# Grid LSTM block, landmark attention with convolution, and a sequential recurrent layer

A Trainium2 kernel in Tile, and a series of changes to it. Each change is traced through the code, then its result is given.

The kernel runs a two-dimensional LSTM over a 64 by 64 grid, a landmark attention layer and a feed-forward recurrence for 16 images, passing `t1`, `t2` and `wx` through DRAM. In `recurrence`, each image's 4096 tokens are cut into 128 chunks of `L` = 32, and eight groups of two images advance all their chunks together for `STEPS` = 44 steps, of which `WARM` = 12 are warm-up. Up to four groups overlap: `product` runs on PE, `state` on DVE and the scalar engine, `turn` adds the transposed states to an `rc_tt` tile loaded from `t2` and stores it, and `check` compares warm-up states with true ones. `tc.manual_schedule` lists PE, DVE, Activation and Pool, so their work keeps the written order, while the loads and stores on `nc.sync` wait for tile slots and data. If the comparison exceeds `AGREE`, `in_order` recomputes the recurrence token by token.

## The inputs

The reference program's inputs, by name, type and shape:

~~~text
x: float32 [16, 64, 64, 128]
L0_conv_wf0: float32 [128, 128]
L0_conv_uf0: float32 [128, 128]
L0_conv_bf0: float32 [128]
L0_conv_wf1: float32 [128, 128]
L0_conv_uf1: float32 [128, 128]
L0_conv_bf1: float32 [128]
L0_conv_wi: float32 [128, 128]
L0_conv_ui: float32 [128, 128]
L0_conv_bi: float32 [128]
L0_conv_wo: float32 [128, 128]
L0_conv_uo: float32 [128, 128]
L0_conv_bo: float32 [128]
L0_conv_wc: float32 [128, 128]
L0_conv_uc: float32 [128, 128]
L0_conv_bc: float32 [128]
L1_attn_gamma: float32 [128]
L1_attn_beta: float32 [128]
L1_attn_w_qkv: float32 [128, 384]
L1_attn_w_out: float32 [128, 128]
L1_attn_b_out: float32 [128]
L1_attn_conv_w: float32 [8, 1, 33, 1]
L1_ffn_W: float32 [128, 128]
L1_ffn_V: float32 [128, 128]
L1_ffn_gamma: float32 [128]
L1_ffn_beta: float32 [128]
~~~

## The kernel

This version passes the check below. Parts that the changes do not touch are left out, as marked.

~~~python
from contextlib import ExitStack
import concourse.bass as bass
import concourse.tile as tile
from concourse import bass_isa, mybir
from concourse.masks import make_identity
from concourse._compat import with_exitstack
F32 = mybir.dt.float32
AF = mybir.ActivationFunctionType
ALU = mybir.AluOpType
AX = mybir.AxisListType
PSUM = bass.MemoryType.PSUM
DRAM = bass.MemoryType.DRAM
P = 128
EPS = 1e-5
def inv_std(nc, pool, out, var, mhalf, tag):
    p, n = var.shape
    ve = pool.tile([P, n], F32, tag=f"{tag}_ve", name=f"{tag}_ve")
    nc.gpsimd.tensor_scalar(ve[:p], var, EPS, None, ALU.add)
    nc.gpsimd.tensor_tensor(out, ve[:p], mhalf[:p, :n], ALU.pow)
def group_stats(nc, tc, x, ident, mhalf, gmean, grstd):
    B, D0, D1, F = x.shape
    N = D0 * D1
    K = N // P
    GS = 4
    with ExitStack() as ctx:
        cp = ctx.enter_context(tc.tile_pool(name="gs_c", bufs=1))
        ld = ctx.enter_context(tc.tile_pool(name="gs_ld", bufs=3))
        sp = ctx.enter_context(tc.tile_pool(name="gs_s", bufs=2))
        ps = ctx.enter_context(tc.tile_pool(name="gs_ps", bufs=4, space=PSUM))
        ps1 = ctx.enter_context(tc.tile_pool(name="gs_ps1", bufs=1, space=PSUM))
        avg = cp.tile([P, P], F32, name="gs_avg")
# ... lines 32 to 37 left out
        mv = cp.tile([P, B, 2], F32, name="gs_mv")
        for b in range(B):
            xb = ld.tile([P, K, F], F32, tag="xb", name="gs_xb")
            nc.sync.dma_start(out=xb, in_=x[b].rearrange("i j f -> (i j) f").rearrange("(p k) f -> p k f", k=K))
            st = sp.tile([P, K // 4, 6], F32, tag="st", name="gs_st")
            for q in range(K // 4):
                tp = ps.tile([P, 4, P], F32, tag="tp", name="gs_tp")
# ... lines 45 to 48 left out
        mean = cp.tile([P, B], F32, name="gs_mean")
        nc.vector.tensor_copy(mean, mv[:, :, 0])
        mg = ps1.tile([P, B], F32, tag="mg", name="gs_mg")
        nc.tensor.matmul(mg, avg, mean, start=True, stop=True)
        nc.vector.tensor_copy(gmean, mg)
        dev = cp.tile([P, B], F32, name="gs_dev")
# ... lines 55 to 57 left out
        vg = ps1.tile([P, B], F32, tag="vg", name="gs_vg")
        nc.tensor.matmul(vg, avg, dev, start=True, stop=True)
        var = cp.tile([P, B], F32, name="gs_var")
        nc.vector.tensor_copy(var, vg)
        inv_std(nc, cp, grstd, var, mhalf, "gs")
def lstm_grid(nc, tc, x, w, u, bias, ident, mhalf, gmean, grstd, t1, acc):
    B, D0, D1, F = x.shape
    S = 2
    HB = B // S
    T = P // HB
    NC = D0 * HB
    KT = NC // P
    AHEAD = 5
    xv = x.rearrange("b i j f -> (i j) b f")
    tv = t1.rearrange("b n f -> n b f")
    with ExitStack() as ctx:
        cp = ctx.enter_context(tc.tile_pool(name="ls_c", bufs=1))
        ld = ctx.enter_context(tc.tile_pool(name="ls_ld", bufs=AHEAD + 4))
        wk = ctx.enter_context(tc.tile_pool(name="ls_wk", bufs=2))
        sm = ctx.enter_context(tc.tile_pool(name="ls_sm", bufs=4))
        ps_z = ctx.enter_context(tc.tile_pool(name="ls_psz", bufs=5, space=PSUM))
        ps_t = ctx.enter_context(tc.tile_pool(name="ls_pst", bufs=1, space=PSUM))
        wt, ut, bt = [], [], []
        for g in range(5):
            a = cp.tile([P, P], F32, name=f"ls_w{g}")
            nc.sync.dma_start(out=a, in_=w[g])
            wt.append(a)
            a = cp.tile([P, P], F32, name=f"ls_u{g}")
            nc.sync.dma_start(out=a, in_=u[g])
            ut.append(a)
            a = cp.tile([P, 1], F32, name=f"ls_b{g}")
            nc.sync.dma_start(out=a, in_=bias[g].rearrange("(p o) -> p o", o=1))
            bt.append(a)
        hs = [cp.tile([P, S, D0 + 1, HB], F32, name=f"ls_h{k}") for k in range(2)]
        cs = [cp.tile([P, S, D0 + 1, HB], F32, name=f"ls_cell{k}") for k in range(2)]
        for a in (*hs, *cs, acc):
            nc.vector.memset(a, 0.0)
        rows = [cp.tile([P, KT, 2 * F + 4], F32, name=f"ls_tt{k}") for k in range(7)]
# ... lines 96 to 99 left out
        def unit(t, d, s0, s1):
# ... lines 101 to 111 left out
            v.parts += [(runs[-1][2] * HB, whole, len(runs))] if whole < len(runs) else []
            def part(a, first):
                return a[:, s0:s1, first : first + v.n].rearrange("p s c b -> p s (c b)")
            hp, hn = hs[(d + 1) % 2], hs[d % 2]
# ... lines 116 to 121 left out
        def view(v, a):
            return a[:, : v.cols].rearrange("p (s x) -> p s x", s=v.ns)
        def span(v, s, i, c):
            return slice((s - v.s0) * v.len + (i - v.lo) * HB, (s - v.s0) * v.len + (i - v.lo + c) * HB)
        def at(v, s, i, c):
            r = v.d + (D1 - 1) * i
            return slice(r, r + (D1 - 1) * (c - 1) + 1, D1 - 1), slice(s * HB, s * HB + HB)
        def norm(v, a):
            return a[:, v.s0 * HB : v.s1 * HB].rearrange("p (s b) -> p s b", b=HB)[:, :, None, :].to_broadcast([P, v.ns, v.n, HB])
        def load(v):
            v.xt = ld.tile([P, KT, F], F32, tag="xt", name="ls_xt")
            for k, s, i, c in v.tiles:
                nc.sync.dma_start(out=v.xt[: c * HB, k, :], in_=xv[at(v, s, i, c)])
        def enter(v):
            xp = ps_t.tile([P, NC], F32, tag="xp", name="ls_xp")
            for k, s, i, c in v.tiles:
                q = c * HB
                nc.tensor.transpose(xp[:, span(v, s, i, c)], v.xt[:q, k, :], ident[:q, :q])
            v.xn = wk.tile([P, NC], F32, tag="xn", name="ls_xn", bufs=4)[:, : v.cols]
            a = v.xn.rearrange("p (s c b) -> p s c b", s=v.ns, b=HB)
            nc.vector.tensor_tensor(
                a, xp[:, : v.cols].rearrange("p (s c b) -> p s c b", s=v.ns, b=HB), norm(v, gmean), ALU.subtract
            )
            nc.gpsimd.tensor_tensor(a, a, norm(v, grstd), ALU.mult)
        def add_states(v):
            v.hsum = view(v, wk.tile([P, NC], F32, tag="hsum", name="ls_hsum"))
            nc.vector.tensor_add(v.hsum, v.hu, v.hl)
        def gate_x(v, g):
            v.z[g] = ps_z.tile([P, NC], F32, tag="z", name="ls_z")
            nc.tensor.matmul(v.z[g][:, : v.cols], wt[g], v.xn, start=True, stop=False)
        def gate_h(v, g):
            hin = (v.hu, v.hl)[g] if g < 2 else v.hsum
            nc.tensor.matmul(view(v, v.z[g]), ut[g], hin, start=False, stop=True)
            a = wk.tile([P, NC], F32, tag=f"g{g}", name=f"ls_g{g}", bufs=3)
            nc.scalar.activation(a[:, : v.cols], v.z[g][:, : v.cols], AF.Tanh if g == 4 else AF.Sigmoid, bias=bt[g])
            v.a[g] = view(v, a)
        def turn(v):
            hq = ps_t.tile([P, KT, P], F32, tag="hq", name="ls_hq")
            for k, s, i, c in v.tiles:
                q = c * HB
                j = (i - v.lo) * HB
                nc.tensor.transpose(hq[:q, k, :], v.ho[:, s - v.s0, j : j + q], ident)
            for q, k0, k1 in v.parts:
                nc.vector.tensor_add(v.tt[:q, k0:k1, 0:F], hq[:q, k0:k1, :], v.xt[:q, k0:k1, :])
        def measure(v):
            for k, s, i, c in v.tiles:
                q = c * HB
                st = sm.tile([P, 6], F32, tag="st", name="ls_st")
                nc.vector.bn_stats(st[:q], v.tt[:q, k, 0:F])
                nc.vector.bn_aggr(v.tt[:q, k, F : F + 2], st[:q])
        def factors(v):
            k = len(v.tiles)
            mean, var = v.tt[:, 0:k, F], v.tt[:, 0:k, F + 1]
            ve = sm.tile([P, 2, KT], F32, tag="ve", name="ls_ve")
# ... lines 176 to 179 left out
            v.nb = sm.tile([P, KT], F32, tag="nb", name="ls_nb")
            nc.gpsimd.tensor_tensor(v.nb[:, :k], mean, v.tt[:, 0:k, F + 3], ALU.mult)
            nc.gpsimd.tensor_scalar(v.nb[:, :k], v.nb[:, :k], -1.0, None, ALU.mult)
        def normalise(v):
            for k, s, i, c in v.tiles:
                q = c * HB
                nc.scalar.activation(
                    v.tt[:q, k, F + 4 :], v.tt[:q, k, 0:F], AF.Identity, bias=v.nb[:q, k : k + 1],
                    scale=v.tt[:q, k, F + 3 : F + 4],
                )
        def store(v):
            for k, s, i, c in v.tiles:
                nc.sync.dma_start(out=tv[at(v, s, i, c)], in_=v.tt[: c * HB, k, :])
        def collect(v):
            yq = ps_t.tile([P, NC], F32, tag="yq", name="ls_yq")
            for k, s, i, c in v.tiles:
                q = c * HB
                nc.tensor.transpose(yq[:, span(v, s, i, c)], v.tt[:q, k, F + 4 :], ident[:q, :q])
            ar = acc[:, v.lo : v.hi, v.s0 * HB : v.s1 * HB].rearrange("p c (s b) -> p s c b", b=HB)
            nc.vector.tensor_add(ar, ar, yq[:, : v.cols].rearrange("p (s c b) -> p s c b", s=v.ns, b=HB))
# ... lines 200 to 209 left out
        def get(t):
            return units[t] if 0 <= t < len(units) else None
# ... lines 212 to 258 left out
def column(nc, pool, vec, name):
    a = pool.tile([P, 1], F32, name=name)
    nc.sync.dma_start(out=a, in_=vec.rearrange("(p o) -> p o", o=1))
    return a
def head_mask(nc, pool, heads):
    mask = pool.tile([P, heads], F32, name="head_mask")
    nc.gpsimd.memset(mask, 1.0)
    dh = P // heads
    for base, sign in ((0, 1), (dh - 1, -1)):
        nc.gpsimd.affine_select(
            out=mask, in_=mask, compare_op=ALU.is_ge, fill=0.0, base=base,
            pattern=[[-dh * sign, heads]], channel_multiplier=sign,
        )
    return mask
def by_head(nc, pool, src, mask, name, bufs=None):
    heads, m = mask.shape[1], src.shape[1]
    a = pool.tile([P, heads, m], F32, tag=name, name=name, bufs=bufs)
    nc.gpsimd.tensor_tensor(
        a, src[:, None, :].to_broadcast([P, heads, m]), mask[:, :, None].to_broadcast([P, heads, m]), ALU.mult
    )
    return a
def landmarks(nc, tc, acc, gamma, beta, wqkv, mask, ident, ql, kl, pinvT):
    B, M = ql.shape[1:]
    H = mask.shape[1]
    NP = H // 2
    ITERS = 6
    GI = 2
    NG = B // GI
    GROUP = 4
    halves = [slice(0, M), slice(M, P)]
    with ExitStack() as ctx:
        cp = ctx.enter_context(tc.tile_pool(name="lm_c", bufs=1))
        wk = ctx.enter_context(tc.tile_pool(name="lm_wk", bufs=GROUP))
        ps = ctx.enter_context(tc.tile_pool(name="lm_ps", bufs=8, space=PSUM))
        def bank():
            return ps.tile([P, GI * NP, M], F32, tag="bank", name="lm_bank")
        def work(tag):
            return wk.tile([P, GI * NP, M], F32, tag=tag, name=f"lm_{tag}")
        gm = cp.tile([P, 1], F32, name="lm_gm")
        nc.vector.tensor_scalar(gm, gamma, 1.0 / M, None, ALU.mult)
        xl = cp.tile([P, M, B], F32, name="lm_xl")
        nc.vector.tensor_scalar(xl, acc, gm, beta, ALU.mult, ALU.add)
        step = 512 // B
        for w, (dst, scale) in enumerate(((ql, 0.25), (kl, 1.0))):
            for i in range(0, M, step):
                p = ps.tile([P, step, B], F32, tag="bank", name="lm_bank")
                nc.tensor.matmul(p, wqkv[:, w * P : (w + 1) * P], xl[:, i : i + step, :], start=True, stop=True)
                nc.scalar.activation(dst[:, :, i : i + step].rearrange("p b i -> p i b"), p, AF.Copy, scale=scale)
        eye = cp.tile([P, M], F32, name="lm_eye")
        nc.vector.tensor_add(eye, ident[:, 0:M], ident[:, M:P])
        eyes = []
        for v in (7.0, 15.0, 13.0):
            t = cp.tile([P, GI * NP, M], F32, name=f"lm_eye{int(v)}")
            nc.vector.tensor_scalar(t, eye[:, None, :].to_broadcast([P, GI * NP, M]), v, None, ALU.mult)
            eyes.append(t)
        def each(f):
            for m in range(GI * NP):
                for r in halves:
                    f(m, r)
        def turned(a):
            p = bank()
            each(lambda m, r: nc.tensor.matmul(p[r, m, :], a[r, m, :], eye[r, :], start=True, stop=True))
            return p
        def products(lhsT, rhs):
            p = bank()
            each(lambda m, r: nc.tensor.matmul(p[r, m, :], lhsT[r, m, :], rhs[r, m, :], start=True, stop=True))
            return p
        X = cp.tile([P, NG, GI * NP, M], F32, name="lm_x")
        XT = cp.tile([P, NG, GI * NP, M], F32, name="lm_xt")
        sums = cp.tile([P, 2, NG, GI * NP], F32, name="lm_sums")
        for k in range(NG):
# ... lines 330 to 335 left out
            mx = wk.tile([P, GI * NP], F32, tag="mx", name="lm_mx")
# ... lines 337 to 346 left out
        top = cp.tile([P, 2], F32, name="lm_top")
        nc.vector.tensor_reduce(top, sums.rearrange("p s b n -> p s (b n)"), AX.X, ALU.max)
        nc.gpsimd.partition_all_reduce(top, top, P, bass_isa.ReduceOp.max)
        z_scale = cp.tile([P, 1], F32, name="lm_zscale")
        nc.vector.tensor_mul(z_scale, top[:, 0:1], top[:, 1:2])
        nc.vector.reciprocal(z_scale, z_scale)
        def eye_minus(i, p, tag):
            a = work(tag)
            nc.vector.scalar_tensor_tensor(
                a.rearrange("p n m -> p (n m)"), p.rearrange("p n m -> p (n m)"), -1.0,
                eyes[i].rearrange("p n m -> p (n m)"), ALU.mult, ALU.add,
            )
            return a
        for k0 in range(0, NG, GROUP):
            ks = range(k0, min(k0 + GROUP, NG))
            z, zT = {}, {}
            for k in ks:
# ... lines 364 to 366 left out
            for it in range(ITERS):
# ... lines 368 to 381 left out
                for k in ks:
                    if it + 1 < ITERS:
                        t = turned(zT[k])
                        z[k] = work("z")
                        nc.vector.tensor_copy(z[k], t)
                    else:
                        for g in range(GI):
                            nc.sync.dma_start(
                                out=pinvT[k * GI + g],
                                in_=zT[k][:, g * NP : (g + 1) * NP, :].rearrange("p n m -> p (n m)"),
                            )
def conv_bands(nc, tc, conv_w, dram, ident, bands, edges):
    H, _, KS, _ = conv_w.shape
    E = edges.shape[2]
    row = H * 3 * P
    with ExitStack() as ctx:
        sp = ctx.enter_context(tc.tile_pool(name="cb_s", bufs=1))
        ps = ctx.enter_context(tc.tile_pool(name="cb_ps", bufs=2, space=PSUM))
        flat = dram.tile([P * (row + 1)], F32, name="cb_flat")
        zero = sp.tile([P, row + 1], F32, name="cb_zero")
        nc.vector.memset(zero, 0.0)
        nc.sync.dma_start(out=flat.rearrange("(m c) -> m c", m=P), in_=zero)
        first = P - KS // 2
        nc.sync.dma_start(
            out=flat.rearrange("(m c) -> m c", m=P)[:, :row].rearrange("m (h c) -> m h c", h=H)[:, :, first : first + KS],
            in_=conv_w.rearrange("h a k c -> (a c) h k").to_broadcast([P, H, KS]),
        )
        tm = sp.tile([P, H, 3, P], F32, name="cb_tm")
        nc.sync.dma_start(out=tm.rearrange("m h s p -> m (h s p)"), in_=flat[: P * row].rearrange("(m c) -> m c", m=P))
        for h in range(H):
            t = ps.tile([P, 3, P], F32, tag="t", name="cb_t")
# ... lines 413 to 417 left out
def attention(nc, tc, t1, gamma, beta, wqkv, w_out, b_out, conv_w, ffn_w, mask, ident, mhalf, dram, ql, kl, pinvT, t2, wx, wx_stats):
    B, N, _ = t1.shape
    F = P
    H = mask.shape[1]
    M = kl.shape[2]
    DH = F // H
    K = N // P
    C = 4
    Q = K // C
    NP = H // 2
    E = W2 = 2 * DH
    GC = C * P
    BF = mybir.dt.bfloat16
    with ExitStack() as ctx:
        cp = ctx.enter_context(tc.tile_pool(name="at_c", bufs=1))
        bands = cp.tile([P, H, P], F32, name="bands")
        edges = cp.tile([P, H, E], F32, name="edges")
        conv_bands(nc, tc, conv_w, dram, ident, bands, edges)
        big = ctx.enter_context(tc.tile_pool(name="at_big", bufs=2))
        wk = ctx.enter_context(tc.tile_pool(name="at_wk", bufs=1))
        sm = ctx.enter_context(tc.tile_pool(name="at_sm", bufs=2))
        ps_q = ctx.enter_context(tc.tile_pool(name="at_psq", bufs=3, space=PSUM))
        ps_s = ctx.enter_context(tc.tile_pool(name="at_pss", bufs=2, space=PSUM))
        def twin():
            return ps_q.tile([P, 2, GC], F32, tag="twin", name="at_twin")
        def bank(shape):
            return ps_s.tile(shape, F32, tag="bank", name="at_bank")
        wo = cp.tile([P, F], F32, name="at_wo")
        nc.sync.dma_start(out=wo, in_=w_out)
        bo = cp.tile([P, F], F32, name="at_bo")
        nc.sync.dma_start(out=bo, in_=b_out.rearrange("(o f) -> o f", o=1).to_broadcast([P, F]))
        wf = cp.tile([P, P], F32, name="at_wf")
        nc.sync.dma_start(out=wf, in_=ffn_w)
        t = bank([P, C, P])
        nc.tensor.transpose(t[:, 0, :], wf, ident)
        wfT = cp.tile([P, P], F32, name="at_wfT")
        nc.vector.tensor_copy(wfT, t[:, 0, :])
        ones = cp.tile([P, W2], F32, name="at_ones")
        nc.vector.memset(ones, 1.0)
        ones_b = cp.tile([P, P], BF, name="at_onesb")
        nc.vector.memset(ones_b, 1.0)
        nth = cp.tile([P, 3], F32, name="at_nth")
        nc.vector.tensor_reduce(nth, ident.rearrange("p (n s) -> p s n", n=NP)[:, 0:3, :], AX.X, ALU.add)
        minus = cp.tile([P, 2, M], F32, name="at_minus")
        nc.vector.tensor_scalar(minus, nth[:, 0:2, None].to_broadcast([P, 2, M]), -1.0, None, ALU.mult)
        heads = cp.tile([P, 2, DH], F32, name="at_heads")
# ... lines 464 to 466 left out
        vs = [cp.tile([P, H, K, DH], F32, name=f"at_vh{k}") for k in range(2)]
        R = cp.tile([P, K, H, DH], F32, name="at_R")
        split = cp.tile([P, NP, W2], F32, name="at_split")
        nc.vector.memset(split, 0.0)
        tops, avs = [], []
        for k in range(2):
            a = cp.tile([P, NP, W2, C], F32, name=f"at_top{k}")
            nc.vector.memset(a, 0.0)
            tops.append(a)
            a = cp.tile([P, NP, 2, DH], F32, name=f"at_av{k}")
            nc.vector.memset(a, 0.0)
            avs.append(a)
        def quarter(n):
            return slice(n * W2, (n + 1) * W2)
        class Image:
            pass
        class Group:
            pass
        def prepare(b):
            im = Image()
            im.b = b
            im.VH = vs[b % 2]
            im.groups = []
            for g in range(Q):
                gr = Group()
                gr.im, gr.g = im, g
                gr.tiles, gr.cols = slice(C * g, C * g + C), slice(g * GC, (g + 1) * GC)
                im.groups.append(gr)
            return im
        def projected(im):
            im.qm = by_head(nc, wk, ql[:, im.b, :], mask, "at_qm", 2).rearrange("p h m -> p (h m)")
            im.mxq = sm.tile([P, NP, Q], F32, tag="mxq", name="at_mxq")
        def attended(im):
            im.km = by_head(nc, wk, kl[:, im.b, :], mask, "at_km", 2).rearrange("p h m -> p (h m)")
            im.PB = wk.tile([P, NP, M], F32, tag="pb", name="at_pb")
            nc.sync.dma_start(out=im.PB.rearrange("p n m -> p (n m)"), in_=pinvT[im.b])
        def load(gr):
            gr.xh = wk.tile([P, C, F], F32, tag="xh", name="at_xh", bufs=3)
            nc.sync.dma_start(out=gr.xh, in_=t1[gr.im.b, gr.cols, F + 4 :].rearrange("(k p) f -> p k f", p=P))
        def load_sum(gr):
            gr.T = wk.tile([P, C, F + 4], F32, tag="T", name="at_T", bufs=3)
            nc.sync.dma_start(out=gr.T, in_=t1[gr.im.b, gr.cols, 0 : F + 4].rearrange("(k p) f -> p k f", p=P))
        def carry(gr):
            T, x = gr.T, gr.T[:, :, 0:F]
            nb = sm.tile([P, 2, C], F32, tag="nb", name="at_nb")
            nc.gpsimd.tensor_tensor(nb[:, 1], T[:, :, F], T[:, :, F + 2], ALU.mult)
            nc.gpsimd.tensor_scalar(nb[:, 0], T[:, :, F + 2], 1.0, None, ALU.add)
            for c in range(C):
                nc.gpsimd.tensor_scalar(
                    x[:, c, :], x[:, c, :], nb[:, 0, c : c + 1], nb[:, 1, c : c + 1], ALU.mult, ALU.subtract
                )
            nc.gpsimd.tensor_tensor(x, x, bo[:, None, :].to_broadcast([P, C, F]), ALU.add)
        def turn(gr):
            p = bank([P, C, P])
            for c in range(C):
                nc.tensor.transpose(p[:, c, :], gr.xh[:, c, :], ident)
            gr.xT = wk.tile([P, GC], F32, tag="xT", name="at_xT")
            nc.scalar.activation(gr.xT, p.rearrange("p c n -> p (c n)"), AF.Identity, bias=beta, scale=gamma)
        def project_keys(gr):
            p = bank([P, GC])
            nc.tensor.matmul(p, wqkv[:, P : 2 * P], gr.xT, start=True, stop=True)
            gr.KT = big.tile([P, GC], F32, tag="KT", name="at_KT", bufs=Q + 1)
            nc.scalar.copy(gr.KT, p)
        def project_queries(gr):
            p = bank([P, GC])
            nc.tensor.matmul(p, wqkv[:, 0:P], gr.xT, start=True, stop=True)
            gr.QT = big.tile([P, GC], F32, tag="QT", name="at_QT", bufs=2 * Q + 1)
            nc.scalar.mul(gr.QT, p, 0.25)
        def project_values(gr):
            p = bank([P, C, F])
            for c in range(C):
                nc.tensor.matmul(p[:, c], gr.xT[:, c * P : (c + 1) * P], wqkv[:, 2 * P : 3 * P], start=True, stop=True)
            gr.V = big.tile([P, C, F], F32, tag="V", name="at_v", bufs=Q + 1)
            nc.scalar.copy(gr.V, p)
            nc.scalar.copy(gr.im.VH[:, :, gr.tiles, :].rearrange("p h k d -> p k h d"), p.rearrange("p k (h d) -> p k h d", h=H))
        def greatest(gr):
            s = [twin(), twin()]
            for n in range(NP):
                nc.tensor.matmul(
                    s[n // 2][:, n % 2], gr.im.qm[quarter(n), n * P : (n + 1) * P], gr.KT[quarter(n)], start=True, stop=True
                )
            for i in range(2):
                nc.vector.tensor_reduce(gr.im.mxq[:, 2 * i : 2 * i + 2, gr.g], s[i], AX.X, ALU.max)
        def shift(im):
            mx = sm.tile([P, NP], F32, tag="mx", name="at_mx")
            nc.vector.tensor_reduce(mx, im.mxq, AX.X, ALU.max)
            part = sm.tile([P, NP], BF, tag="part", name="at_part")
            nc.vector.tensor_scalar(part, mx, -1.0, None, ALU.mult)
            nc.vector.tensor_copy(split[:, :, 0], part)
            nc.vector.scalar_tensor_tensor(mx, mx, -1.0, split[:, :, 0], ALU.mult, ALU.subtract)
            part = sm.tile([P, NP], BF, tag="part", name="at_part")
            nc.vector.tensor_copy(part, mx)
            nc.vector.tensor_copy(split[:, :, 1], part)
            nc.vector.tensor_tensor(split[:, :, 2], mx, split[:, :, 1], ALU.subtract)
        def turn_shift(im):
            p = bank([P, P])
            nc.tensor.transpose(p, split.rearrange("p n s -> p (n s)"), ident)
            im.minus = wk.tile([P, P], BF, tag="minus", name="at_minus3")
            nc.scalar.copy(im.minus, p)
            im.sums = sm.tile([P, P], F32, tag="sums", name="at_sums")
            im.total = wk.tile([P, NP, P], F32, tag="total", name="at_total")
        def weigh(gr):
# ... lines 569 to 581 left out
            gr.e = wk.tile([P, NP, C, P], F32, tag="e", name="at_e")
            gr.s = s
        def weights(gr, i):
            nc.scalar.activation(
                gr.e[:, 2 * i : 2 * i + 2].rearrange("p n c m -> p (n c m)"), gr.s[i].rearrange("p n m -> p (n m)"), AF.Exp
            )
        def values(gr):
# ... lines 589 to 596 left out
            if gr.g == 0:
                nc.vector.tensor_copy(im.sums, p)
            else:
                nc.vector.tensor_tensor(im.sums, p, im.sums, ALU.add)
        def add_weights(gr):
            e, total = gr.e, gr.im.total
            if gr.g == 0:
                nc.gpsimd.tensor_tensor(total, e[:, :, 0, :], e[:, :, 1, :], ALU.add)
            for c in range(0 if gr.g else 2, C):
                nc.gpsimd.tensor_tensor(total, total, e[:, :, c, :], ALU.add)
        def convolve(im, half, pair, js=(0, 1)):
# ... lines 608 to 611 left out
            for j in js:
                h = 2 * pair + j
                vh = im.VH[:, h]
                nc.tensor.matmul(cv[:, j], bands[:, h, :], vh[:, lo:hi], start=True, stop=True)
                first, last = slice(0, E), slice(P - E, P)
                for rows, tok, d in ((last, first, -1), (first, last, 1)):
                    a, z = max(lo, -d), min(hi, K - d)
                    nc.tensor.matmul(
                        cv[tok, j, a - lo : z - lo], edges[rows, h, :], vh[rows, a + d : z + d],
# ... lines 621 to 624 left out
        def gather(im):
# ... lines 626 to 630 left out
            rs = sm.tile([P, NP], F32, tag="rs", name="at_rs")
            nc.vector.reciprocal(rs, at[:, 1, :].rearrange("p (n c) -> p n c", n=NP)[:, :, 0])
            for j in range(2):
                rows = slice(j * M, (j + 1) * M)
                nc.vector.tensor_tensor(
                    im.AV[rows, :, j, :], at[rows, 0, :].rearrange("p (n j d) -> p n j d", n=NP, j=2)[:, :, j, :],
                    rs[rows, :, None].to_broadcast([M, NP, DH]), ALU.mult,
                )
        def combine(im):
            p = bank([P, NP, W2])
            for n in range(NP):
                for j in range(2):
                    r = slice(j * M, (j + 1) * M)
                    nc.tensor.matmul(p[r, n], im.PB[r, n, :], im.AV[r, n], start=True, stop=True)
            im.G = wk.tile([P, NP, W2], F32, tag="G", name="at_G", bufs=2)
            nc.vector.tensor_copy(im.G, p)
        def compare(gr):
            s = [twin(), twin()]
            for c in range(C):
                for n in range(NP):
                    nc.tensor.matmul(
                        s[n // 2][:, n % 2, c * P : (c + 1) * P], gr.QT[quarter(n), c * P : (c + 1) * P],
                        gr.im.km[quarter(n), n * P : (n + 1) * P], start=True, stop=True,
                    )
            gr.top = tops[gr.g % 2]
            gr.s = s
        def topmost(gr, i):
            nc.vector.tensor_reduce(
                gr.top[:, 2 * i : 2 * i + 2, 0:2, :].rearrange("p n j c -> p n c j"),
                gr.s[i].rearrange("p n (c j m) -> p n c j m", c=C, j=2), AX.X, ALU.max,
            )
        def turn_top(gr):
            p = bank([P, C, P])
            for c in range(C):
                nc.tensor.transpose(p[:, c, :], gr.top[:, :, :, c].rearrange("p n s -> p (n s)"), ident)
            gr.tT = wk.tile([P, GC], F32, tag="topT", name="at_topT")
            nc.scalar.copy(gr.tT, p.rearrange("p c n -> p (c n)"))
        def soften(gr):
# ... lines 669 to 676 left out
            gr.eT = wk.tile([P, NP, GC], F32, tag="eT", name="at_eT", bufs=1)
# ... lines 678 to 681 left out
        def attend(gr):
# ... lines 683 to 688 left out
            dT = wk.tile([P, GC // 32, 2, DH], F32, tag="dT", name="at_dT", bufs=1)
            nc.vector.transpose(dT.rearrange("p t j d -> p (t j d)"), den)
            rT = sm.tile([P, GC // 32, 2], F32, tag="rT", name="at_rT")
            nc.vector.reciprocal(rT, dT[:, :, :, 0])
            rd = wk.tile([P, GC // 32, 2, DH], F32, tag="dT", name="at_rd", bufs=1).rearrange("p t j d -> p (t j d)")
            nc.vector.transpose(rd, rT[:, :, :, None].to_broadcast([P, GC // 32, 2, DH]))
            gr.oT = wk.tile([P, GC], F32, tag="oT", name="at_oT", bufs=2)
            nc.vector.tensor_tensor(gr.oT, o, rd, ALU.mult)
        def add_convolved(gr):
            p = gr.den.rearrange("p (c n) -> p c n", c=C)
            for c in range(C):
                nc.tensor.transpose(p[:, c, :], R[:, C * gr.g + c].rearrange("p h d -> p (h d)"), ident)
            nc.vector.tensor_tensor(gr.oT, p.rearrange("p c n -> p (c n)"), gr.oT, ALU.add)
        def output(gr):
            p = bank([P, C, F])
            for c in range(C):
                nc.tensor.matmul(p[:, c, :], gr.oT[:, c * P : (c + 1) * P], wo, start=True, stop=True)
            gr.u = wk.tile([P, C, F], F32, tag="u", name="at_u", bufs=2)
            nc.vector.tensor_tensor(gr.u, p, gr.T[:, :, 0:F], ALU.add)
            nc.sync.dma_start(out=t2[gr.im.b, gr.cols, :].rearrange("(k p) f -> p k f", p=P), in_=gr.u)
        def measure(gr):
            mu = sm.tile([P, C, 2], F32, tag="mu", name="at_mu")
            for c in range(C):
                st = sm.tile([P, 6], F32, tag="st", name="at_st")
                nc.vector.bn_stats(st, gr.u[:, c, :])
                nc.vector.bn_aggr(mu[:, c, :], st)
            gr.r3 = r3 = sm.tile([P, C], F32, tag="r3", name="at_r3")
            inv_std(nc, sm, r3, mu[:, :, 1], mhalf, "at3")
            gr.nb = nb = sm.tile([P, C], F32, tag="nb3", name="at_nb3")
            nc.gpsimd.tensor_tensor(nb, mu[:, :, 0], r3, ALU.mult)
            nc.gpsimd.tensor_scalar(nb, nb, -1.0, None, ALU.mult)
        def normalise(gr):
            gr.z = wk.tile([P, C, F], F32, tag="z", name="at_z")
            for c in range(C):
                nc.scalar.activation(
                    gr.z[:, c, :], gr.u[:, c, :], AF.Identity, bias=gr.nb[:, c : c + 1], scale=gr.r3[:, c : c + 1]
                )
        def turn_output(gr):
            p = bank([P, C, P])
            for c in range(C):
                nc.tensor.transpose(p[:, c, :], gr.z[:, c, :], ident)
            gr.zT = wk.tile([P, GC], F32, tag="zT", name="at_zT", bufs=1)
            nc.scalar.copy(gr.zT, p.rearrange("p c n -> p (c n)"))
        def feed(gr):
            p = bank([P, GC])
            nc.tensor.matmul(p, wfT, gr.zT, start=True, stop=True)
            nc.vector.bn_stats(wx_stats[:, gr.im.b * Q + gr.g, :], p)
            fx = wk.tile([P, GC], F32, tag="fx", name="at_fx", bufs=1)
            nc.scalar.copy(fx, p)
            nc.sync.dma_start(out=wx[gr.im.b, :, gr.cols], in_=fx)
        images = {b: prepare(b) for b in range(B)}
        def group(s):
            b, g = divmod(s, Q)
            return images[b].groups[g] if b in images else None
        def step(s):
            b, q = divmod(s, Q)
            new, mid, cur, prev = group(s), group(s - Q), group(s - 2 * Q), group(s - 2 * Q - 1)
            conv = (images.get(b - 2), 1, q) if q < Q // 2 else (images.get(b - 1), 0, q - Q // 2)
            early = q == Q // 2 - 1
            if cur:
# ... lines 749 to 756 left out
            if cur:
                topmost(cur, 1)
            if mid and q == 0:
                turn_shift(mid.im)
            if conv[0] and early:
                convolve(*conv)
            if new:
                project_queries(new)
                project_values(new)
            if prev:
                output(prev)
            if cur and q == 0:
                gather(cur.im)
            if prev:
# ... lines 771 to 776 left out
            if mid:
                weights(mid, 1)
                add_weights(mid)
            if conv[0] and not early:
                convolve(*conv, (0,))
            if new:
# ... lines 783 to 785 left out
            if prev:
                normalise(prev)
            if conv[0] and not early:
                convolve(*conv, (1,))
            if cur and q == 0:
                combine(cur.im)
            if cur:
# ... lines 793 to 808 left out
            if after := group(s + 3):
                load(after)
            if after := group(s + 2 - 2 * Q):
                load_sum(after)
        with tc.manual_schedule(
            engines={mybir.EngineType.PE, mybir.EngineType.DVE, mybir.EngineType.Activation, mybir.EngineType.Pool}
        ):
            projected(images[0])
            for g in range(3):
                load(group(g))
            turn(group(0))
            for s in range(Q * (B + 2) + 1):
                step(s)
def recurrence(nc, tc, wx, wx_stats, t2, ffn_v, gamma, beta, ident, mhalf, out):
    B, H, N = wx.shape
    CH = P
    L = N // CH
    S = 8
    NB = L // S
    GI = 2
    LANES = 4
    WARM = 12
    AGREE = 2.0 ** -18
    NG = B // GI
    STEPS = WARM + L
    APART = STEPS // LANES
    with ExitStack() as ctx:
        cp = ctx.enter_context(tc.tile_pool(name="rc_c", bufs=1))
        vT = cp.tile([P, P], F32, name="rc_vT")
        scale = cp.tile([P, 1], F32, name="rc_scale")
        shift = cp.tile([P, 1], F32, name="rc_shift")
        res = cp.tile([P, NG], F32, name="rc_res")
        with ExitStack() as fast:
            wp = fast.enter_context(tc.tile_pool(name="rc_wp", bufs=LANES + 1))
            tp = fast.enter_context(tc.tile_pool(name="rc_tp", bufs=3))
            st = fast.enter_context(tc.tile_pool(name="rc_st", bufs=LANES))
            ps_z = fast.enter_context(tc.tile_pool(name="rc_psz", bufs=4, space=PSUM))
            ps_t = fast.enter_context(tc.tile_pool(name="rc_pst", bufs=4, space=PSUM))
            v = cp.tile([P, P], F32, name="rc_v")
            nc.sync.dma_start(out=v, in_=ffn_v)
            vp = ps_t.tile([P, 4, P], F32, tag="t", name="rc_t")
            nc.tensor.transpose(vp[:, 0, :], v, ident)
            nc.vector.tensor_copy(vT, vp[:, 0, :])
            mv = cp.tile([P, 2], F32, name="rc_mv")
# ... lines 853 to 859 left out
            def load(g):
                gr = Group()
                gr.g = g
                gr.images = slice(g * GI, (g + 1) * GI)
                gr.w = wp.tile([P, GI, CH, L], F32, tag="w", name="rc_w")
                for i in range(GI):
                    nc.sync.dma_start(out=gr.w[:, i].rearrange("p c l -> p (c l)"), in_=wx[g * GI + i])
                gr.tt = {}
                return gr
            def rows(a, gr, k):
                return a[gr.images].rearrange("b (c l) f -> c b l f", l=L)[:, :, k * S : (k + 1) * S, :]
            def load_sum(gr, k):
                gr.tt[k] = tp.tile([P, GI, S, H], F32, tag="tt", name="rc_tt")
                nc.sync.dma_start(out=gr.tt[k], in_=rows(t2, gr, k))
            def begin(gr):
                gr.a = st.tile([P, GI, CH], F32, tag="a", name="rc_a")
                gr.b = st.tile([P, GI, CH], F32, tag="b", name="rc_b")
                gr.y0 = st.tile([P, GI, CH], F32, tag="y0", name="rc_y0")
                for t in (gr.a, gr.b, gr.y0):
                    nc.vector.memset(t[:, :, 0:1], 0.0)
                gr.last = None
            def product(gr):
                gr.z = None
                if gr.last is not None:
                    gr.z = ps_z.tile([P, GI, CH], F32, tag="z", name="rc_z")
                    nc.tensor.matmul(gr.z, vT, gr.last, start=True, stop=True)
            def state(gr, n):
                if n < WARM:
                    w, z = gr.w[:, :, 0 : CH - 1, L - WARM + n], slice(1, CH)
                    gr.last = gr.y0 if n == WARM - 1 else (gr.a, gr.b)[n % 2]
                    y = gr.last[:, :, 1:CH]
                else:
                    w, z = gr.w[:, :, :, n - WARM], slice(0, CH)
                    gr.last = y = w
                if gr.z is None:
                    nc.scalar.activation(y, w, AF.Sigmoid, bias=shift, scale=scale)
                else:
                    nc.vector.scalar_tensor_tensor(y, w, scale, gr.z[:, :, z], ALU.mult, ALU.add)
                    nc.scalar.activation(y, y, AF.Sigmoid, bias=shift)
            def turn(gr, s):
                yp = ps_t.tile([P, GI, 2, P], F32, tag="t", name="rc_t")
                for i in range(GI):
                    for j in range(2):
                        nc.tensor.transpose(yp[:, i, j, :], gr.w[:, i, :, s + j], ident)
                k, r = divmod(s, S)
                tt = gr.tt[k][:, :, r : r + 2, :]
                nc.vector.tensor_add(tt, yp, tt)
                if r == S - 2:
                    nc.sync.dma_start(out=rows(out, gr, k), in_=gr.tt[k])
            def check(gr):
                d = gr.a[:, :, 1:CH]
                nc.vector.tensor_sub(d, gr.y0[:, :, 1:CH], gr.last[:, :, 0 : CH - 1])
                nc.vector.tensor_reduce(res[:, gr.g : gr.g + 1], d, AX.XY, ALU.max, apply_absolute_value=True)
            starts = [APART * (g % LANES) + (STEPS + 1) * (g // LANES) for g in range(NG)]
            groups, loaded = {}, 0
            with tc.manual_schedule(
                engines={mybir.EngineType.PE, mybir.EngineType.DVE, mybir.EngineType.Activation, mybir.EngineType.Pool}
            ):
                for t in range(max(starts) + STEPS + 1):
                    while loaded < NG and starts[loaded] - APART <= t:
                        groups[loaded] = load(loaded)
                        loaded += 1
                    live = [(groups[g], t - starts[g]) for g in range(NG) if 0 <= t - starts[g] <= STEPS]
                    for gr, n in live:
                        if n == 0:
                            begin(gr)
                        if n < STEPS:
                            product(gr)
                    for gr, n in live:
                        if n < STEPS:
                            state(gr, n)
                    for gr, n in live:
                        s = n - WARM
                        if s + S // 2 >= 0 and (s + S // 2) % S == 0 and (s + S // 2) // S < NB:
                            load_sum(gr, (s + S // 2) // S)
                        if s > 0 and s % 2 == 0:
                            turn(gr, s - 2)
                        if n == STEPS:
                            check(gr)
        worst = cp.tile([P, 1], F32, name="rc_worst")
        nc.vector.tensor_reduce(worst, res, AX.X, ALU.max)
        nc.gpsimd.partition_all_reduce(worst, worst, P, bass_isa.ReduceOp.max)
        flag = cp.tile([P, 1], mybir.dt.int32, name="rc_flag")
        nc.vector.tensor_scalar(flag, worst, AGREE, None, ALU.is_gt)
        again = nc.values_load(flag[0:1, 0:1], min_val=0, max_val=1)
        with tc.If(again != 0):
            in_order(nc, tc, wx, t2, vT, scale, shift, ident, out)
def in_order(nc, tc, wx, t2, vT, scale, shift, ident, out):
    B, H, N = wx.shape
    SB = 512 // B
    with ExitStack() as ctx:
        cp = ctx.enter_context(tc.tile_pool(name="io_c", bufs=1))
        ld = ctx.enter_context(tc.tile_pool(name="io_ld", bufs=1))
        wk = ctx.enter_context(tc.tile_pool(name="io_wk", bufs=1))
        ps_z = ctx.enter_context(tc.tile_pool(name="io_psz", bufs=4, space=PSUM))
        ps_t = ctx.enter_context(tc.tile_pool(name="io_pst", bufs=2, space=PSUM))
        state = cp.tile([P, B], F32, name="io_state")
        nc.vector.memset(state, 0.0)
        with tc.For_i(0, N, P) as n0:
            wt = ld.tile([P, B, P], F32, tag="wt", name="io_wt")
            nc.gpsimd.dma_start(out=wt, in_=wx[:, :, bass.ds(n0, P)].rearrange("b h t -> h b t"))
            tt = ld.tile([P, B, H], F32, tag="tt", name="io_tt")
            nc.gpsimd.dma_start(out=tt, in_=t2[:, bass.ds(n0, P), :].rearrange("b t f -> t b f"))
            ws = wk.tile([P, P, B], F32, tag="ws", name="io_ws")
            nc.gpsimd.tensor_scalar(ws, wt.rearrange("p b t -> p t b"), scale, shift, ALU.mult, ALU.add)
            ys = wk.tile([P, P, B], F32, tag="ys", name="io_ys")
            last = state
            for s in range(0, P, SB):
                z = ps_z.tile([P, SB, B], F32, tag="z", name="io_z")
# ... lines 969 to 974 left out
            for b in range(0, B, 4):
                yp = ps_t.tile([P, 4, P], F32, tag="t", name="io_t")
# ... lines 977 to 980 left out
GATES = ("f0", "f1", "i", "o", "c")
_INS = (
# ... lines 983 to 987 left out
_OUTS = [((16, 64, 64, 128), "float32")]
@with_exitstack
def kernel_body(ctx: ExitStack, tc: tile.TileContext, ins: dict, out: bass.AP):
# ... lines 991 to 993 left out
    N = D0 * D1
    HEADS = ins["L1_attn_conv_w"].shape[0]
    const = ctx.enter_context(tc.tile_pool(name="const", bufs=1))
    dram = ctx.enter_context(tc.tile_pool(name="scratch", bufs=1, space=DRAM))
    ident = const.tile([P, P], F32, name="ident")
    make_identity(nc, ident)
    mhalf = const.tile([P, 32], F32, name="mhalf")
    nc.gpsimd.memset(mhalf, -0.5)
    mask = head_mask(nc, const, HEADS)
    wqkv = const.tile([P, 3 * P], F32, name="wqkv")
    nc.sync.dma_start(out=wqkv, in_=ins["L1_attn_w_qkv"])
    gamma, beta, fgamma, fbeta = (
        column(nc, const, ins[f"L1_{k}"], k) for k in ("attn_gamma", "attn_beta", "ffn_gamma", "ffn_beta")
    )
    t1 = dram.tile([B, N, 2 * F + 4], F32, name="t1")
    t2 = dram.tile([B, N, F], F32, name="t2")
    wx = dram.tile([B, P, N], F32, name="wx")
    pinvT = dram.tile([B, P, HEADS // 2 * D0], F32, name="pinvT")
    wx_stats = const.tile([P, B * N // 512, 6], F32, name="wx_stats")
    with tc.tile_pool(name="lmk", bufs=1) as lmk:
        ql = lmk.tile([P, B, D0], F32, name="ql")
        kl = lmk.tile([P, B, D0], F32, name="kl")
        with tc.tile_pool(name="first", bufs=1) as first:
            acc = first.tile([P, D0, B], F32, name="acc")
            gmean = first.tile([P, B], F32, name="gmean")
            grstd = first.tile([P, B], F32, name="grstd")
# ... lines 1020 to 1023 left out
        attention(
            nc, tc, t1, gamma, beta, wqkv, ins["L1_attn_w_out"], ins["L1_attn_b_out"], ins["L1_attn_conv_w"],
            ins["L1_ffn_W"], mask, ident, mhalf, dram, ql, kl, pinvT, t2, wx, wx_stats,
        )
    recurrence(
        nc, tc, wx, wx_stats, t2, ins["L1_ffn_V"], fgamma, fbeta, ident, mhalf, out.rearrange("b i j f -> b (i j) f")
    )
def kernel(**inputs):
# ... lines 1032 to 1036 left out
    for name in _INS:
        a = _np.ascontiguousarray(inputs[name])
        arrays[f"in_{name}_dram"] = a
        args[name] = nc.dram_tensor(f"in_{name}_dram", a.shape, mybir.dt.from_np(a.dtype), kind="ExternalInput").ap()
    outs = [
        nc.dram_tensor(f"out_{i}_dram", shape, mybir.dt.from_np(_np.dtype(dtype)), kind="ExternalOutput").ap()
# ... lines 1043 to 1049 left out
~~~

## The check

Each version is built for the chip and then run in the instruction-level simulator with its race detector on. The run must end, and the outputs must be finite and agree with the reference within bounds. A version can fail by a data race (a PSUM bank conflict among them), a semaphore race, a deadlock, NaN or inf, wrong values, a read of memory that it has not written, or a refusal by the build. The simulator fills memory that was never written with NaN and refuses most reads of bytes that still belong to an earlier tile. Tile gives a tile its slot at its first write; tiles of one tag take their slots in the order in which the code first writes them, while other ready work may be reordered; a deadlock over slots is found when the kernel is built.

## Change 1, to the kernel above

~~~diff
--- before.py
+++ after.py
@@ -823,10 +823,12 @@
     B, H, N = wx.shape
     CH = P
     L = N // CH
-    S = 8
+    S = 4
+    AHEAD = 3
     NB = L // S
     GI = 2
     LANES = 4
+    PARTS = 8
     WARM = 12
     AGREE = 2.0 ** -18
     NG = B // GI
@@ -840,8 +842,8 @@
         res = cp.tile([P, NG], F32, name="rc_res")
         with ExitStack() as fast:
             wp = fast.enter_context(tc.tile_pool(name="rc_wp", bufs=LANES + 1))
-            tp = fast.enter_context(tc.tile_pool(name="rc_tp", bufs=3))
-            st = fast.enter_context(tc.tile_pool(name="rc_st", bufs=LANES))
+            tp = fast.enter_context(tc.tile_pool(name="rc_tp", bufs=8))
+            st = fast.enter_context(tc.tile_pool(name="rc_st", bufs=2))
             ps_z = fast.enter_context(tc.tile_pool(name="rc_psz", bufs=4, space=PSUM))
             ps_t = fast.enter_context(tc.tile_pool(name="rc_pst", bufs=4, space=PSUM))
             v = cp.tile([P, P], F32, name="rc_v")
~~~

In `recurrence` the change sets `S` to 4, adds the constants `AHEAD` and `PARTS`, gives pool `rc_tp` eight buffers instead of three, and gives pool `rc_st` two instead of `LANES`. Two things are to be checked: whether every `rc_tt` tile gets its slot before the first `turn` that needs it, and whether `begin` can obtain `rc_a`, `rc_b` and `rc_y0` slots while earlier groups await `check`.

With `S = 4`, a group loads tile k at its step 10+4k, first turns it at 14+4k and stores it at 16+4k. One lane therefore holds at most two `rc_tt` tiles, and at most four groups overlap, so at most eight tiles are live against eight slots. In the written order every `turn` has its tile.

`starts` is 0, 11, 22, 33, 45 and so on. `begin` gives groups 0 and 1 both slots of tag `a`. Group 0 still needs its tile at t = 44, because `check` writes `d = gr.a[:, :, 1:CH]`. Group 2's `begin` comes at t = 22, and its `nc.vector.memset` of `gr.a` waits for a slot.

That slot is released by group 0's `check`, which is DVE work written at 44. `tc.manual_schedule` keeps DVE in written order, so `check` stands behind the memset that waits for it. With DVE stopped, no further `rc_tt` tile is stored and no `rc_w` slot comes back, so those loads fill up too. `rc_y0` has the same fault with two slots, but the loop in `begin` clears `gr.a` first.

Verdict: it deadlocks.

Result: the version deadlocked.

~~~text
DeadlockException: Deadlock detected!
Tile rc_a_48921 (needed by I-48924, InstMemset from kernel.py::881) is waiting for a slot of tag 'a' of pool 'rc_st' (bufs=2); all of that tag's slots are held by rc_a_48739, rc_a_48793.
Tile rc_tt_49148 (needed by I-49149, InstDMACopy from kernel.py::875) is waiting for a slot of tag 'tt' of pool 'rc_tp' (bufs=8); all of that tag's slots are held by rc_tt_48873, rc_tt_48912, rc_tt_48932, rc_tt_48983, rc_tt_49003, rc_tt_49061, rc_tt_49081, rc_tt_49127.
Tile rc_w_49453 (needed by I-49454, InstDMACopy from kernel.py::868) is waiting for a slot of tag 'w' of pool 'rc_wp' (bufs=5); all of that tag's slots are held by rc_w_48733, rc_w_48736, rc_w_48788, rc_w_48914, rc_w_49156.
If the tiles on a line above must be live at the same time, raise bufs= for their tag or give some of them another tag.
[cut]
~~~

## Change 2, to the kernel above

~~~diff
--- before.py
+++ after.py
@@ -831,7 +831,7 @@
     AGREE = 2.0 ** -18
     NG = B // GI
     STEPS = WARM + L
-    APART = STEPS // LANES
+    APART = 9
     with ExitStack() as ctx:
         cp = ctx.enter_context(tc.tile_pool(name="rc_c", bufs=1))
         vT = cp.tile([P, P], F32, name="rc_vT")
@@ -874,7 +874,7 @@
             def begin(gr):
                 gr.a = st.tile([P, GI, CH], F32, tag="a", name="rc_a")
                 gr.b = st.tile([P, GI, CH], F32, tag="b", name="rc_b")
-                gr.y0 = st.tile([P, GI, CH], F32, tag="y0", name="rc_y0")
+                gr.y0 = st.tile([P, GI, CH], F32, tag="y0", name="rc_y0", bufs=LANES)
                 for t in (gr.a, gr.b, gr.y0):
                     nc.vector.memset(t[:, :, 0:1], 0.0)
                 gr.last = None
@@ -911,12 +911,13 @@
                 nc.vector.tensor_sub(d, gr.y0[:, :, 1:CH], gr.last[:, :, 0 : CH - 1])
                 nc.vector.tensor_reduce(res[:, gr.g : gr.g + 1], d, AX.XY, ALU.max, apply_absolute_value=True)
             starts = [APART * (g % LANES) + (STEPS + 1) * (g // LANES) for g in range(NG)]
+            due = [starts[g - LANES - 1] + STEPS + 1 if g > LANES else starts[g] - 2 * APART for g in range(NG)]
             groups, loaded = {}, 0
             with tc.manual_schedule(
                 engines={mybir.EngineType.PE, mybir.EngineType.DVE, mybir.EngineType.Activation, mybir.EngineType.Pool}
             ):
                 for t in range(max(starts) + STEPS + 1):
-                    while loaded < NG and starts[loaded] - APART <= t:
+                    while loaded < NG and due[loaded] <= t:
                         groups[loaded] = load(loaded)
                         loaded += 1
                     live = [(groups[g], t - starts[g]) for g in range(NG) if 0 <= t - starts[g] <= STEPS]
~~~

The change spaces group starts by `APART = 9`, states `bufs=LANES` for `rc_y0`, and times each `load` by a new list `due`. Two things are to be checked: whether each `rc_w` load finds a slot whose earlier group has finished, and whether three `rc_tt` slots serve the lanes at this spacing in the order in which `load_sum` and `turn` are written.

`starts` becomes 0, 9, 18, 27, 45, 54, 63, 72 and `due` becomes -18, -9, 0, 9, 27, 45, 54, 63. Groups 0 to 4 take the five `rc_w` slots. Group 5 asks at t = 45, one step after group 0's last `turn` and `check` at 44; groups 6 and 7 follow groups 1 and 2 in the same way, 54 after 53 and 63 after 62. In the written order these loads have slots.

With `S = 8`, a group loads tile k at its step 8+8k, first turns it at 14+8k and stores it at 20+8k. Loads are written at t = 32, 33, 34 for groups 0, 1, 2, which take the slots freed at 36, 37, 38 and keep them until 44, 45, 46. Group 3's first load is written at 35, and its first `turn` is at 41.

That `nc.vector.tensor_add(tt, yp, tt)` waits for its load, the load for a slot, and the slot for the add at 44, which DVE holds behind the one at 41. The circle is closed with three slots for four turning lanes. Group 0's `check` at 44 is stuck as well, so group 5's `rc_w` load also waits forever.

Verdict: it deadlocks.

Result: the version deadlocked.

~~~text
DeadlockException: Deadlock detected!
Tile rc_w_49511 (needed by I-49512, InstDMACopy from kernel.py::866) is waiting for a slot of tag 'w' of pool 'rc_wp' (bufs=5); all of that tag's slots are held by rc_w_48733, rc_w_48736, rc_w_48739, rc_w_48783, rc_w_49037.
Tile rc_tt_49261 (needed by I-49262, InstDMACopy from kernel.py::873) is waiting for a slot of tag 'tt' of pool 'rc_tp' (bufs=3); all of that tag's slots are held by rc_tt_49171, rc_tt_49201, rc_tt_49231.
If the tiles on a line above must be live at the same time, raise bufs= for their tag or give some of them another tag.
  line 1046, in kernel: with tile.TileContext(nc) as tc:
~~~

## Change 3, to the kernel above

~~~diff
--- before.py
+++ after.py
@@ -823,15 +823,17 @@
     B, H, N = wx.shape
     CH = P
     L = N // CH
-    S = 8
+    S = 4
+    AHEAD = 3
     NB = L // S
     GI = 2
     LANES = 4
+    PARTS = 8
     WARM = 12
     AGREE = 2.0 ** -18
     NG = B // GI
     STEPS = WARM + L
-    APART = STEPS // LANES
+    APART = 9
     with ExitStack() as ctx:
         cp = ctx.enter_context(tc.tile_pool(name="rc_c", bufs=1))
         vT = cp.tile([P, P], F32, name="rc_vT")
@@ -840,8 +842,8 @@
         res = cp.tile([P, NG], F32, name="rc_res")
         with ExitStack() as fast:
             wp = fast.enter_context(tc.tile_pool(name="rc_wp", bufs=LANES + 1))
-            tp = fast.enter_context(tc.tile_pool(name="rc_tp", bufs=3))
-            st = fast.enter_context(tc.tile_pool(name="rc_st", bufs=LANES))
+            tp = fast.enter_context(tc.tile_pool(name="rc_tp", bufs=8))
+            st = fast.enter_context(tc.tile_pool(name="rc_st", bufs=2))
             ps_z = fast.enter_context(tc.tile_pool(name="rc_psz", bufs=4, space=PSUM))
             ps_t = fast.enter_context(tc.tile_pool(name="rc_pst", bufs=4, space=PSUM))
             v = cp.tile([P, P], F32, name="rc_v")
@@ -857,15 +859,17 @@
             nc.vector.tensor_sub(shift, beta, shift)
             class Group:
                 pass
-            def load(g):
+            def place(g):
                 gr = Group()
                 gr.g = g
                 gr.images = slice(g * GI, (g + 1) * GI)
                 gr.w = wp.tile([P, GI, CH, L], F32, tag="w", name="rc_w")
-                for i in range(GI):
-                    nc.sync.dma_start(out=gr.w[:, i].rearrange("p c l -> p (c l)"), in_=wx[g * GI + i])
                 gr.tt = {}
                 return gr
+            def load_part(gr, n):
+                i, k = divmod(n, PARTS // GI)
+                part = slice(k * N * GI // PARTS, (k + 1) * N * GI // PARTS)
+                nc.sync.dma_start(out=gr.w[:, i].rearrange("p c l -> p (c l)")[:, part], in_=wx[gr.g * GI + i, :, part])
             def rows(a, gr, k):
                 return a[gr.images].rearrange("b (c l) f -> c b l f", l=L)[:, :, k * S : (k + 1) * S, :]
             def load_sum(gr, k):
@@ -874,7 +878,7 @@
             def begin(gr):
                 gr.a = st.tile([P, GI, CH], F32, tag="a", name="rc_a")
                 gr.b = st.tile([P, GI, CH], F32, tag="b", name="rc_b")
-                gr.y0 = st.tile([P, GI, CH], F32, tag="y0", name="rc_y0")
+                gr.y0 = st.tile([P, GI, CH], F32, tag="y0", name="rc_y0", bufs=LANES)
                 for t in (gr.a, gr.b, gr.y0):
                     nc.vector.memset(t[:, :, 0:1], 0.0)
                 gr.last = None
@@ -907,18 +911,22 @@
                 if r == S - 2:
                     nc.sync.dma_start(out=rows(out, gr, k), in_=gr.tt[k])
             def check(gr):
-                d = gr.a[:, :, 1:CH]
+                d = st.tile([P, GI, CH - 1], F32, tag="d", name="rc_d", bufs=1)
                 nc.vector.tensor_sub(d, gr.y0[:, :, 1:CH], gr.last[:, :, 0 : CH - 1])
                 nc.vector.tensor_reduce(res[:, gr.g : gr.g + 1], d, AX.XY, ALU.max, apply_absolute_value=True)
             starts = [APART * (g % LANES) + (STEPS + 1) * (g // LANES) for g in range(NG)]
-            groups, loaded = {}, 0
+            due = [starts[g - LANES - 1] + STEPS + 1 if g > LANES else starts[g] - 2 * APART for g in range(NG)]
+            groups = {}
             with tc.manual_schedule(
                 engines={mybir.EngineType.PE, mybir.EngineType.DVE, mybir.EngineType.Activation, mybir.EngineType.Pool}
             ):
                 for t in range(max(starts) + STEPS + 1):
-                    while loaded < NG and starts[loaded] - APART <= t:
-                        groups[loaded] = load(loaded)
-                        loaded += 1
+                    for g in range(NG):
+                        if t == max(due[g], 0):
+                            groups[g] = place(g)
+                        for n in range(PARTS):
+                            if t == max(due[g] + n, 0):
+                                load_part(groups[g], n)
                     live = [(groups[g], t - starts[g]) for g in range(NG) if 0 <= t - starts[g] <= STEPS]
                     for gr, n in live:
                         if n == 0:
@@ -930,8 +938,8 @@
                             state(gr, n)
                     for gr, n in live:
                         s = n - WARM
-                        if s + S // 2 >= 0 and (s + S // 2) % S == 0 and (s + S // 2) // S < NB:
-                            load_sum(gr, (s + S // 2) // S)
+                        if s + AHEAD >= 0 and (s + AHEAD) % S == 0 and (s + AHEAD) // S < NB:
+                            load_sum(gr, (s + AHEAD) // S)
                         if s > 0 and s % 2 == 0:
                             turn(gr, s - 2)
                         if n == STEPS:
~~~

The change loads `rc_w` in `PARTS` pieces timed by `due`, sets `S`, `AHEAD` and `APART` anew, resizes `rc_tp` and `rc_st`, and gives `check` its own `rc_d` tile. Two things are to be checked: whether two slots each of `rc_a` and `rc_b` suffice for groups starting nine steps apart, and whether all pieces of a group's `rc_w` are issued before `state` first reads it.

In warm-up, `state` alternates `(gr.a, gr.b)[n % 2]` up to n = 10 and writes `gr.y0` at n = 11. `rc_a` is last read by `product` at n = 11 and `rc_b` at n = 10, since `check` now writes `rc_d`. Groups start at 0, 9, 18, 27, 45, so group 2 at t = 18 finds group 0's pair released at 11, and group 3 at 27 finds group 1's released at 20. `rc_y0` lives until `check`; group 4 begins at 45, after group 0's `check` at 44, so four slots hold. The single `rc_d` slot is written and reduced by DVE in order.

Each piece is 4096·2/8 = 1024 columns, four per image, eight per group. `due` is -18, -9, 0, 9, 27, 45, 54, 63; groups 0 and 1 issue everything at t = 0, and the others finish at `due` + 7, while their starts are `due` + 18 or + 9. `place` precedes its pieces, and groups 5, 6 and 7 find slots free after 44, 53 and 62.

`rc_tt` tiles are loaded at 9+4k and stored at 16+4k: two per lane, four lanes, eight slots.

Verdict: it passes the check.

Result: the version passed the check.

## Change 4, on top of change 3

~~~diff
--- before.py
+++ after.py
@@ -842,8 +842,8 @@
         res = cp.tile([P, NG], F32, name="rc_res")
         with ExitStack() as fast:
             wp = fast.enter_context(tc.tile_pool(name="rc_wp", bufs=LANES + 1))
-            tp = fast.enter_context(tc.tile_pool(name="rc_tp", bufs=8))
-            st = fast.enter_context(tc.tile_pool(name="rc_st", bufs=2))
+            tp = fast.enter_context(tc.tile_pool(name="rc_tp", bufs=3))
+            st = fast.enter_context(tc.tile_pool(name="rc_st", bufs=LANES))
             ps_z = fast.enter_context(tc.tile_pool(name="rc_psz", bufs=4, space=PSUM))
             ps_t = fast.enter_context(tc.tile_pool(name="rc_pst", bufs=4, space=PSUM))
             v = cp.tile([P, P], F32, name="rc_v")
~~~

The change sets pool `rc_tp` to three buffers instead of eight and pool `rc_st` to `LANES` instead of two; `S`, `AHEAD` and `APART` stay. Two things are to be checked: whether `rc_a`, `rc_b`, `rc_y0` and `rc_d` each have a slot when first written, and whether each `rc_tt` tile can be loaded before its first `turn`, given when the tile three earlier is stored.

`check` writes its own `rc_d`, so `rc_a` and `rc_b` are last read by `product` at n = 11 and n = 10. Groups start at 0, 9, 18, 27, 45, 54, 63, 72; four slots give groups 0 to 3 one each, and group 4 comes long after group 0's release. `rc_y0` is held until `check`; group 4's begin at 45 follows group 0's `check` at 44, and later groups keep the same distance of 45 steps. `rc_d` has one slot, filled and reduced by DVE before the next `check`.

With `AHEAD = 3` and `S = 4`, a tile loaded at step t is first turned at t + 5 and stored at t + 7. Loads fall at start + 9 + 4k, k = 0 to 7. Modulo 4 the groups give 1, 2, 3, 0, 2, 3, 0, 1, and equal residues never overlap: group 1 loads from 18 to 46, group 4 from 54 to 82.

So no two loads share a step. The tile three earlier was loaded no later than t - 3 and is stored by t + 4, one step before the first `turn` at t + 5. Three slots suffice.

Verdict: it passes the check.

Result: the version passed the check.

## Change 5, to the kernel above

~~~diff
--- before.py
+++ after.py
@@ -823,7 +823,8 @@
     B, H, N = wx.shape
     CH = P
     L = N // CH
-    S = 8
+    S = 4
+    AHEAD = 3
     NB = L // S
     GI = 2
     LANES = 4
~~~

The change halves `S` in `recurrence` from 8 to 4, which doubles `NB`, and adds a constant `AHEAD`; `load_sum` is still timed by `S // 2`. Two things are to be checked: whether `turn` and `load_sum` cover every row of `t2` and `out` exactly once, and whether three `rc_tt` slots are freed in time for each lane's next `turn`.

`NB` is 32/4 = 8. `load_sum` fires when `(s + S // 2) % S == 0`, at group steps 10, 14, … 38, for k = 0 to 7. `turn(gr, s - 2)` takes 0, 2, … 30; `divmod(s, S)` gives each k the rows r = 0 and r = 2, and the store comes at `r == S - 2`, which is 2. Eight tiles of four rows cover the 32 tokens of every chunk once in `t2` and once in `out`.

A tile loaded at step t is first turned at t + 4 and stored at t + 6. Groups start at 0, 11, 22, 33, 45, 56, 67, 78, so their loads span 10–38, 21–49, 32–60, 43–71, 55–83, 66–94, 77–105, 88–116. A group and the third one after it never overlap: 38 before 43, 49 before 55, 60 before 66, 71 before 77, 83 before 88.

A lane loads only every fourth step, so any three consecutive steps hold at most three loads, even where groups 3 and 4 load together. The tile three earlier was loaded no later than t - 3 and stored by t + 3, before the `turn` at t + 4.

Verdict: it passes the check.

Result: the version passed the check.

## Change 6, on top of change 5

~~~diff
--- before.py
+++ after.py
@@ -832,7 +832,7 @@
     AGREE = 2.0 ** -18
     NG = B // GI
     STEPS = WARM + L
-    APART = STEPS // LANES
+    APART = 9
     with ExitStack() as ctx:
         cp = ctx.enter_context(tc.tile_pool(name="rc_c", bufs=1))
         vT = cp.tile([P, P], F32, name="rc_vT")
@@ -912,12 +912,13 @@
                 nc.vector.tensor_sub(d, gr.y0[:, :, 1:CH], gr.last[:, :, 0 : CH - 1])
                 nc.vector.tensor_reduce(res[:, gr.g : gr.g + 1], d, AX.XY, ALU.max, apply_absolute_value=True)
             starts = [APART * (g % LANES) + (STEPS + 1) * (g // LANES) for g in range(NG)]
+            due = [starts[g - LANES - 1] + STEPS + 1 if g > LANES else starts[g] - 2 * APART for g in range(NG)]
             groups, loaded = {}, 0
             with tc.manual_schedule(
                 engines={mybir.EngineType.PE, mybir.EngineType.DVE, mybir.EngineType.Activation, mybir.EngineType.Pool}
             ):
                 for t in range(max(starts) + STEPS + 1):
-                    while loaded < NG and starts[loaded] - APART <= t:
+                    while loaded < NG and due[loaded] <= t:
                         groups[loaded] = load(loaded)
                         loaded += 1
                     live = [(groups[g], t - starts[g]) for g in range(NG) if 0 <= t - starts[g] <= STEPS]
~~~

The change starts groups `APART = 9` steps apart and issues each `load` at the step given by a new list `due`. Two things are to be checked: whether three `rc_tt` slots are released early enough for every `turn` when four lanes overlap at this spacing, and whether each `rc_w` slot is free of its previous group's reads at the step `due` names.

In the version it starts from, `S` is 4 and `load_sum` leads by `S // 2`, so a tile loaded at step t is first turned at t + 4 and stored at t + 6. Starts are now 0, 9, 18, 27, 45, 54, 63, 72, and loads fall at start + 10 + 4k, k = 0 to 7. Modulo 4 the groups give 2, 3, 0, 1, 3, 0, 1, 2. Groups of equal residue are apart in time: 10–38 and 82–110, 19–47 and 55–83, 28–56 and 64–92, 37–65 and 73–101.

Hence no step holds two loads. The tile three earlier was loaded no later than t - 3 and is stored by t + 3, ahead of the first `turn` at t + 4. Four overlapping lanes never need a fourth slot.

`due` is -18, -9, 0, 9, 27, 45, 54, 63, which rises, so the `while` meets each in turn. Groups 0 to 4 fill five `rc_w` slots. Groups 5, 6, 7 load at 45, 54, 63, while groups 0, 1, 2 have their last `turn` and `check` at 44, 53, 62. Each of these three loads also precedes its group's start by nine steps.

Verdict: it passes the check.

Result: the version passed the check.
